# A change to a kernel

A Trainium2 kernel in Tile for eight cores. Each change is traced through the code before it is run; then its result is given, and at the end why.

## The inputs

From the reference program:

~~~python
kernel_name = 'mk_seq_postln_d1_jaxref_r4_168f1f'
_drawn_inputs = setup_float32
def setup_float32(seed: int=0):
    np.random.seed(seed)
    _w = jnp.asarray
    def _L0_attn_setup():
        import jax, jax.numpy as jnp
        import numpy as np
        EMBED_DIM = 256
        NUM_HEADS = 16
        HEAD_DIM = EMBED_DIM // NUM_HEADS
        def _kernel_exp(x):
            return jnp.exp(x - jnp.max(x, axis=-1, keepdims=True))
        key = jax.random.key(0)
        ks = jax.random.split(key, 9)
        s = 1.0 / np.sqrt(EMBED_DIM)
        inp = {'x': jax.random.normal(ks[0], (4, 2048, EMBED_DIM), dtype=jnp.float32)}
        for i, name in enumerate(['q', 'k', 'v', 'o']):
            inp[f'W{name}'] = jax.random.uniform(ks[1 + 2 * i], (EMBED_DIM, EMBED_DIM), jnp.float32, -s, s)
            inp[f'b{name}'] = jax.random.uniform(ks[2 + 2 * i], (EMBED_DIM,), jnp.float32, -s, s)
        return inp
    _L0_attn_in = _L0_attn_setup()
    def _L0_ffn_setup():
        import jax, jax.numpy as jnp
        import numpy as np
        EPS = 1e-05
        def _quantize(W):
            gamma = jnp.mean(jnp.abs(W))
            return jnp.clip(jnp.round(W / (gamma + EPS)), -1.0, 1.0)
        key = jax.random.key(0)
        k_x, k_w1, k_b1, k_w2, k_b2 = jax.random.split(key, 5)
        n_embd = 256
        d_ff = 4 * n_embd
        B, S = (4, 1024)
        bound1 = 1.0 / np.sqrt(n_embd)
        bound2 = 1.0 / np.sqrt(d_ff)
        x = jax.random.normal(k_x, (B, S, n_embd), dtype=jnp.float32)
        W1 = jax.random.uniform(k_w1, (d_ff, n_embd), jnp.float32, -bound1, bound1)
        b1 = jax.random.uniform(k_b1, (d_ff,), jnp.float32, -bound1, bound1)
        W2 = jax.random.uniform(k_w2, (n_embd, d_ff), jnp.float32, -bound2, bound2)
        b2 = jax.random.uniform(k_b2, (n_embd,), jnp.float32, -bound2, bound2)
        return {'x': x, 'W1': W1, 'b1': b1, 'W2': W2, 'b2': b2}
    _L0_ffn_in = _L0_ffn_setup()
    _d = {'L0_attn_x': _L0_attn_in['x'], 'L0_attn_Wq': _L0_attn_in['Wq'], 'L0_attn_bq': _L0_attn_in['bq'], 'L0_attn_Wk': _L0_attn_in['Wk'], 'L0_attn_bk': _L0_attn_in['bk'], 'L0_attn_Wv': _L0_attn_in['Wv'], 'L0_attn_bv': _L0_attn_in['bv'], 'L0_attn_Wo': _L0_attn_in['Wo'], 'L0_attn_bo': _L0_attn_in['bo'], 'L0_ffn_W1': _L0_ffn_in['W1'], 'L0_ffn_b1': _L0_ffn_in['b1'], 'L0_ffn_W2': _L0_ffn_in['W2'], 'L0_ffn_b2': _L0_ffn_in['b2']}
    _x0 = _d['L0_attn_x']
    _d['L0_attn_x'] = jax.random.normal(jax.random.fold_in(jax.random.key(0), 1), (16, 512, 256), dtype=_x0.dtype)
    del _x0
    return _d
def setup_float32(seed=0):
    import zlib
    import numpy as np
    out = dict(_drawn_inputs(seed))
    spreads = {}
    factors = {'L0_attn_Wq': 8.0,
     'L0_attn_bq': 24.817,
     'L0_attn_Wk': 8.0,
     'L0_attn_bk': 23.091,
     'L0_attn_Wv': 3.863,
     'L0_attn_bv': 2.863,
     'L0_ffn_b1': 21.866,
     'L0_ffn_b2': 64.0}
    for name, (base, spread) in spreads.items():
        noise = np.random.default_rng([zlib.crc32(name.encode()), seed]).standard_normal(out[name].shape)
        drawn = base * np.exp(spread * noise) if base else spread * noise
        out[name] = jnp.asarray(drawn.astype(out[name].dtype))
    for name, factor in factors.items():
        out[name] = (out[name] * factor).astype(out[name].dtype)
    return out
def setup_inputs():
    return {k: jnp.asarray(v).astype(jnp.bfloat16) for k, v in setup_float32(0).items()}
~~~

## The kernel

This version passes the check below.

~~~python
import concourse.bass as bass
from concourse import mybir
from concourse.libnrt import PhysicalAddress, get_dma_mask_from_physical, logical_to_physical_core_id
F32 = mybir.dt.float32
BF16 = mybir.dt.bfloat16
ALU = mybir.AluOpType
ACT = mybir.ActivationFunctionType
AX = mybir.AxisListType
ET = mybir.EngineType
D = 256
DFF = 1024
NB = 2
NT = 4
LN_EPS = 1e-5
W_EPS = 1e-5
DEN_EPS = 1e-6
CHUNKS = [(0, 0, 4), (1, 0, 2), (1, 2, 4)]
def input_shard_spec():
    core = ("core_a", "core_b", "hbm")
    return {"L0_attn_x": (core, None, None), "L0_ffn_W1": (core, None), "L0_ffn_W2": (None, core)}
def kernel(tc, ins, outs):
    nc = tc.nc
    x, out = ins["L0_attn_x"], outs[0]
    out_v = out.rearrange("(c b) (p t) d -> p c b (t d)", b=NB, t=NT)
    import contextlib
    with contextlib.ExitStack() as st:
        const = st.enter_context(tc.tile_pool(name="const", bufs=1))
        wk = st.enter_context(tc.tile_pool(name="wk", bufs=2))
        sm = st.enter_context(tc.tile_pool(name="sm", bufs=4))
        ps_t = st.enter_context(tc.tile_pool(name="ps_t", bufs=2, space=bass.MemoryType.PSUM))
        ps_m = st.enter_context(tc.tile_pool(name="ps_m", bufs=5, space=bass.MemoryType.PSUM))
        ps_k = st.enter_context(tc.tile_pool(name="ps_k", bufs=1, space=bass.MemoryType.PSUM))
        xs = [const.tile([128, NT, D], BF16, name=f"x{b}") for b in range(NB)]
        wn = {k: const.tile([128, 2, D], BF16, name=f"w{k}n") for k in "qkvo"}
        w1n = const.tile([128, D], BF16, name="w1n")
        w2n = const.tile([128, 2, 128], BF16, name="w2n")
        brow = const.tile([128, 512], BF16, name="brow")
        bv_bc = const.tile([128, D], BF16, name="bv_bc")
        bo_bc = const.tile([128, D], BF16, name="bo_bc")
        b2_bc = const.tile([128, D], BF16, name="b2_bc")
        b1_c = const.tile([128, 8], BF16, name="b1_c")
        ident = const.tile([128, 128], BF16, name="ident")
        sel = const.tile([128, 128], BF16, name="sel")
        ones_f = const.tile([128, 128], F32, name="ones_f")
        mask = const.tile([128, 136], BF16, name="mask")
        lneps = const.tile([128, 1], F32, name="lneps")
        b1_f = const.tile([128, 8], F32, name="b1_f")
        recv = const.tile([128, 7, NB, NT, D], BF16, name="recv")
        every = const.tile([128, 8, 512], BF16, name="every")
        grec = const.tile([1, 8, 2], F32, name="grec")
        def wload(eng, k):
            eng.dma_start(out=wn[k][:], in_=ins[f"L0_attn_W{k}"].rearrange("(a p) d -> p a d", p=128))
        nc.vector.memset(ident[:], 0.0)
        nc.vector.memset(brow[:], 0.0)
        nc.vector.memset(sel[:], 0.0)
        nc.vector.memset(sel[0:1, :], 1.0)
        nc.vector.memset(ones_f[:], 1.0)
        nc.vector.memset(lneps[:], LN_EPS)
        nc.sync.dma_start(out=xs[0][:], in_=x[0, :, :].rearrange("(p t) d -> p t d", t=NT))
        wload(nc.scalar, "q")
        wload(nc.sync, "k")
        wload(nc.scalar, "v")
        nc.scalar.preload_act_table_set("natural_log_exp_and_others")
        nc.sync.dma_start(out=w1n[:], in_=ins["L0_ffn_W1"][:, :])
        nc.sync.dma_start(out=w2n[:], in_=ins["L0_ffn_W2"].rearrange("(a p) f -> p a f", p=128))
        nc.gpsimd.affine_select(out=ident[:], in_=ident[:], compare_op=ALU.not_equal, fill=1.0, base=0,
                                pattern=[[-1, 128]], channel_multiplier=1)
        for j, k in enumerate("qk"):
            nc.gpsimd.dma_start(out=brow[0:1, j * D : (j + 1) * D], in_=ins[f"L0_attn_b{k}"][:].unsqueeze(0))
        nc.gpsimd.dma_start(out=bv_bc[:], in_=ins["L0_attn_bv"][:].partition_broadcast(128))
        nc.sync.dma_start(out=xs[1][:], in_=x[1, :, :].rearrange("(p t) d -> p t d", t=NT))
        wload(nc.sync, "o")
        nc.sync.dma_start(out=bo_bc[:], in_=ins["L0_attn_bo"][:].partition_broadcast(128))
        nc.sync.dma_start(out=b2_bc[:], in_=ins["L0_ffn_b2"][:].partition_broadcast(128))
        nc.sync.dma_start(out=b1_c[:], in_=ins["L0_ffn_b1"].rearrange("(c p) -> p c", p=128))
        warm = ps_m.tile([128, 512], F32, name="mm")
        for _ in range(8):
            nc.tensor.matmul(warm[:], brow[:, 0:128], brow[:], start=True, stop=True)
        nc.gpsimd.memset(mask[:], 1.0)
        for sl, pat in ((mask[:, 0:128], [[-16, 8], [0, 16]]), (mask[:, 128:136], [[-16, 8]])):
            nc.gpsimd.affine_select(out=sl, in_=sl, compare_op=ALU.is_ge, fill=0.0, base=0, pattern=pat, channel_multiplier=1)
            neg = [[-s, n] for s, n in pat]
            nc.gpsimd.affine_select(out=sl, in_=sl, compare_op=ALU.is_ge, fill=0.0, base=15, pattern=neg, channel_multiplier=-1)
        nc.gpsimd.tensor_copy(b1_f[:], b1_c[:])
        wT = const.tile([128, 2, 768], BF16, name="wT")
        woT = const.tile([128, 2, D], BF16, name="woT")
        vcopy = lambda o, i: nc.vector.tensor_copy(o, i)
        acopy = lambda o, i: nc.scalar.copy(o, i)
        def tpose_attn(k, dst, copy):
            pt = ps_t.tile([128, 2, D], BF16, name="tp")
            for i in range(2):
                for a in range(2):
                    nc.tensor.transpose(pt[:, i, a * 128 : (a + 1) * 128], wn[k][:, a, i * 128 : (i + 1) * 128], ident[:])
            copy(dst, pt[:])
        xT = [const.tile([128, 2, NT * 128], BF16, name=f"xT{b}") for b in range(NB)]
        def rows_T(src, dst, copy):
            pt = ps_t.tile([128, 2, NT * 128], BF16, name="tp")
            for t in range(NT):
                for i in range(2):
                    nc.tensor.transpose(pt[:, i, t * 128 : (t + 1) * 128], src(t)[:, i * 128 : (i + 1) * 128], ident[:])
            copy(dst, pt[:])
        gs = const.tile([128, 2], F32, name="gs")
        gp = const.tile([1, 2], F32, name="gp")
        gt = const.tile([128, 2], F32, name="gt")
        thr = const.tile([128, 2], F32, name="thr")
        nthr = const.tile([128, 2], F32, name="nthr")
        mine = const.tile([128, 512], BF16, name="mine")
        cc = st.enter_context(tc.collective(replica_groups=[list(range(8))], shared_outs=[recv[:], every[:], grec[:]], sems=2 + len(CHUNKS)))
        def gamma_send():
            nc.vector.tensor_reduce(gs[:, 0:1], w1n[:], AX.X, ALU.add, apply_absolute_value=True)
            nc.vector.tensor_reduce(gs[:, 1:2], w2n[:], AX.XY, ALU.add, apply_absolute_value=True)
            pg = ps_m.tile([128, 512], F32, name="mm")
            nc.tensor.matmul(pg[:, 0:2], ones_f[:], gs[:], start=True, stop=True)
            nc.vector.tensor_copy(gp[:], pg[0:1, 0:2])
            inc = cc.remote_dma_broadcast_einops(grec[:], gp[:], remote_sem=cc.sems[0], repeat="R p f -> S p R f")
            cc.wait_inc(cc.sems[0], inc, acquire=[grec[:]])
        def quant_send():
            pg = ps_m.tile([128, 512], F32, name="mm")
            nc.tensor.matmul(pg[:, 0:16], ones_f[0:1, :], grec[:].rearrange("p r j -> p (r j)"), start=True, stop=True)
            nc.vector.tensor_reduce(gt[:], pg[:, 0:16].rearrange("p (r j) -> p j r", j=2), AX.X, ALU.add)
            nc.vector.tensor_scalar(thr[:], gt[:], 0.5 / (D * DFF), 0.5 * W_EPS, ALU.mult, ALU.add)
            nc.vector.tensor_scalar(nthr[:], thr[:], -1.0, None, ALU.mult)
            wq = const.tile([128, 2, 256], BF16, name="wq")
            for j, w in enumerate((w1n[:], w2n[:].rearrange("p a f -> p (a f)"))):
                a = wk.tile([128, 256], BF16, name="qa")
                nc.vector.tensor_scalar(a[:], w, nthr[:, j : j + 1], -1.0, ALU.is_ge, ALU.add)
                nc.vector.scalar_tensor_tensor(wq[:, j, :], w, thr[:, j : j + 1], a[:], ALU.is_gt, ALU.add)
            pt = ps_t.tile([128, 4, 128], BF16, name="tp")
            for j in range(2):
                for i in range(2):
                    nc.tensor.transpose(pt[:, 2 * j + i, :], wq[:, j, i * 128 : (i + 1) * 128], ident[:])
            acopy(mine[:], pt[:].rearrange("p a f -> p (a f)"))
            inc = cc.remote_dma_broadcast_einops(every[:], mine[:], remote_sem=cc.sems[1], repeat="R p f -> S p R f")
            cc.wait_inc(cc.sems[1], inc, acquire=[every[:]])
        qke = [const.tile([128, NT, 512], BF16, name=f"qke{b}") for b in range(NB)]
        vs = [const.tile([128, NT, 2, 136], BF16, name=f"v{b}") for b in range(NB)]
        for b in range(NB):
            nc.gpsimd.memset(vs[b][:, :, :, 128:136], 1.0)
        xb = [const.tile([128, NT, D], F32, name=f"xb{b}") for b in range(NB)]
        def qkv(b):
            for t in range(NT):
                lhs = [xT[b][:, i, t * 128 : (t + 1) * 128] for i in range(2)]
                pq = ps_m.tile([128, 512], F32, name="mm")
                for i in range(2):
                    nc.tensor.matmul(pq[:], lhs[i], wT[:, i, 0:512], start=(i == 0), stop=False)
                nc.tensor.matmul(pq[:], sel[:], brow[:, 0:512], start=False, stop=True)
                if t % 2 == 0:
                    pv = ps_m.tile([128, 2, D], F32, name="mm")
                for i in range(2):
                    nc.tensor.matmul(pv[:, t % 2, :], lhs[i], wT[:, i, 512:768], start=(i == 0), stop=(i == 1))
                pq3 = pq[:].rearrange("p (h d) -> p h d", d=16)
                mx = sm.tile([128, 32], F32, name="mx")
                nc.vector.tensor_reduce(mx[:], pq3, AX.X, ALU.max)
                qd = wk.tile([128, 32, 16], BF16, name="qd")
                nc.vector.tensor_tensor(qd[:], pq3, mx[:].unsqueeze(2).broadcast_to([128, 32, 16]), ALU.subtract)
                nc.scalar.activation(qke[b][:, t, :], qd[:].rearrange("p h d -> p (h d)"), ACT.Exp)
                if t % 2 == 1:
                    vr = wk.tile([128, 2, D], BF16, name="vr")
                    acopy(vr[:], pv[:])
                    nc.gpsimd.tensor_tensor(vs[b][:, t - 1 : t + 1, :, 0:128], vr[:].rearrange("p t (h d) -> p t h d", d=128),
                                            bv_bc[:].rearrange("p (h d) -> p h d", d=128).unsqueeze(1).broadcast_to([128, 2, 2, 128]), ALU.add)
        x1 = [const.tile([128, NT, D], BF16, name=f"x1_{b}") for b in range(NB)]
        x1b = [const.tile([128, NT, D], F32, name=f"x1b{b}") for b in range(NB)]
        x1T = [const.tile([128, 2, NT * 128], BF16, name=f"x1T{b}") for b in range(NB)]
        def ln(z, dst, t0, n, tag):
            mv = sm.tile([128, n, 2], F32, name=f"mv{tag}")
            for j in range(n):
                bs = sm.tile([128, 6], F32, name="bs")
                nc.vector.bn_stats(bs[:], z[:, j, :])
                nc.vector.bn_aggr(mv[:, j, :], bs[:])
            rs = sm.tile([128, n], F32, name=f"rs{tag}")
            nc.scalar.activation(rs[:], mv[:, :, 1], ACT.Ln, bias=lneps[:])
            nc.scalar.activation(rs[:], rs[:], ACT.Exp, scale=-0.5)
            for j in range(n):
                nc.vector.tensor_scalar(dst(t0 + j), z[:, j, :], mv[:, j, 0:1], rs[:, j : j + 1], ALU.subtract, ALU.mult)
        def attn(b):
            nc.gpsimd.tensor_tensor(xb[b][:], xs[b][:], bo_bc[:].unsqueeze(1).broadcast_to([128, NT, D]), ALU.add)
            qT = wk.tile([128, 2, NT * 128], BF16, name="qT")
            rows_T(lambda t: qke[b][:, t, 0:D], qT[:], acopy)
            pk = ps_k.tile([128, 2, 136], F32, name="kv")
            for h in range(2):
                for t in range(NT):
                    nc.tensor.matmul(pk[:, h, :], qke[b][:, t, D + h * 128 : D + (h + 1) * 128], vs[b][:, t, h, :], start=(t == 0), stop=(t == NT - 1))
            kvx = wk.tile([128, 2, 136], BF16, name="kvx")
            nc.vector.tensor_tensor(kvx[:], pk[:], mask[:].unsqueeze(1).broadcast_to([128, 2, 136]), ALU.mult)
            pd = ps_m.tile([128, NT, 16], F32, name="mm")
            for t in range(NT):
                for h in range(2):
                    nc.tensor.matmul(pd[:, t, 8 * h : 8 * h + 8], qT[:, h, t * 128 : (t + 1) * 128], kvx[:, h, 128:136], start=True, stop=True)
            rd = sm.tile([128, NT * 16], F32, name="rd")
            nc.vector.tensor_scalar(rd[:], pd[:].rearrange("p t h -> p (t h)"), DEN_EPS, None, ALU.add)
            nc.vector.reciprocal(rd[:], rd[:])
            ys = wk.tile([128, NT, D], BF16, name="ys")
            for u in range(2):
                py = ps_m.tile([128, 2, D], F32, name="mm")
                for t in range(2):
                    for h in range(2):
                        nc.tensor.matmul(py[:, t, h * 128 : (h + 1) * 128], qT[:, h, (2 * u + t) * 128 : (2 * u + t + 1) * 128], kvx[:, h, 0:128], start=True, stop=True)
                nc.vector.tensor_tensor(ys[:, 2 * u : 2 * u + 2, :].rearrange("p t (h e) -> p (t h) e", e=16), py[:].rearrange("p t (h e) -> p (t h) e", e=16),
                                        rd[:, 32 * u : 32 * u + 32].unsqueeze(2).broadcast_to([128, 32, 16]), ALU.mult)
            yT = wk.tile([128, 2, NT * 128], BF16, name="yT")
            rows_T(lambda t: ys[:, t, :], yT[:], acopy)
            for u in range(2):
                po = ps_m.tile([128, 2, D], F32, name="mm")
                for t in range(2):
                    for h in range(2):
                        nc.tensor.matmul(po[:, t, :], yT[:, h, (2 * u + t) * 128 : (2 * u + t + 1) * 128], woT[:, h, :], start=(h == 0), stop=(h == 1))
                z = wk.tile([128, 2, D], F32, name="z")
                nc.vector.tensor_tensor(z[:], po[:], xb[b][:, 2 * u : 2 * u + 2, :], ALU.add)
                ln(z, lambda t: x1[b][:, t, :], 2 * u, 2, "a")
                nc.gpsimd.tensor_tensor(x1b[b][:, 2 * u : 2 * u + 2, :], x1[b][:, 2 * u : 2 * u + 2, :], b2_bc[:].unsqueeze(1).broadcast_to([128, 2, D]), ALU.add)
            rows_T(lambda t: x1[b][:, t, :], x1T[b][:], acopy)
        yo = [const.tile([128, NT, D], BF16, name=f"yo{b}") for b in range(NB)]
        hT = [const.tile([128, 8, NT * 128], BF16, name=f"hT{b}") for b in range(NB)]
        def ffn(b):
            for c in range(8):
                ph = ps_m.tile([128, NT * 128], F32, name="mm")
                for i in range(2):
                    nc.tensor.matmul(ph[:], every[:, c, i * 128 : (i + 1) * 128], x1T[b][:, i, :], start=(i == 0), stop=(i == 1))
                if c % 4 < 3:
                    nc.scalar.activation(hT[b][:, c, :], ph[:], ACT.Relu, bias=b1_f[:, c : c + 1])
                else:
                    nc.vector.tensor_scalar(hT[b][:, c, :], ph[:], b1_f[:, c : c + 1], 0.0, ALU.add, ALU.max)
            for u in range(2):
                po = ps_m.tile([128, 2, D], F32, name="mm")
                for t in range(2):
                    for c in range(8):
                        nc.tensor.matmul(po[:, t, :], hT[b][:, c, (2 * u + t) * 128 : (2 * u + t + 1) * 128], every[:, c, 256:512], start=(c == 0), stop=(c == 7))
                z = wk.tile([128, 2, D], F32, name="z")
                nc.vector.tensor_tensor(z[:], po[:], x1b[b][:, 2 * u : 2 * u + 2, :], ALU.add)
                ln(z, lambda t: yo[b][:, t, :], 2 * u, 2, "f")
        rows_T(lambda t: xs[0][:, t, :], xT[0][:], vcopy)
        tpose_attn("q", wT[:, :, 0:256], vcopy)
        tpose_attn("k", wT[:, :, 256:512], acopy)
        tpose_attn("v", wT[:, :, 512:768], acopy)
        gamma_send()
        qkv(0)
        quant_send()
        rows_T(lambda t: xs[1][:, t, :], xT[1][:], vcopy)
        tpose_attn("o", woT[:], acopy)
        attn(0)
        qkv(1)
        attn(1)
        ffn(0)
        ffn(1)
        for arm in tc.SwitchCoreId([ET.Pool, ET.SP]):
            node = arm.node_id_4
            first = arm.logical - arm.logical % 8
            rank = arm.logical % 8
            target = logical_to_physical_core_id(first, node, trn_type="TRN2")
            masks = []
            for r in range(1, 8):
                ph = logical_to_physical_core_id(first + r, node, trn_type="TRN2")
                masks.append(get_dma_mask_from_physical(ph, target))
            if rank == 0:
                cc.wait_entry_barrier(synchronizes=[recv[:]])
                for k, (b, t0, t1) in enumerate(CHUNKS):
                    nc.sync.dma_start(out=out_v[:, 0, b, t0 * D : t1 * D], in_=yo[b][:, t0:t1, :].rearrange("p t d -> p (t d)"))
                    cc.wait_inc(cc.sems[2 + k], sum(m.bit_count() for m in masks), acquire=[recv[:, :, b, t0:t1, :]])
                    nc.sync.dma_start(out=out_v[:, 1:8, b, t0 * D : t1 * D], in_=recv[:, :, b, t0:t1, :].rearrange("p c t d -> p c (t d)"))
            else:
                pa = PhysicalAddress.from_phys(target, node_id=node)
                for k, (b, t0, t1) in enumerate(CHUNKS):
                    cc.remote_dma(recv[:, rank - 1, b, t0:t1, :], yo[b][:, t0:t1, :], remote_sem=cc.sems[2 + k],
                                  pid=pa.pnc, routing_id=pa.rid, dma_engine_mask=masks[rank - 1])
~~~

## The check

Each version is built for the chip and then run in the instruction-level simulator with its race detector on. The run must end, and the outputs must be finite and agree with the reference within bounds. A version can fail by a data race, a semaphore race, a deadlock, NaN or inf, wrong values, a read of memory that it has not written, or a refusal by the build. The simulator fills memory that was never written with NaN and refuses most reads of bytes that still belong to an earlier tile. Tile gives a tile its slot at its first write; tiles of one tag take their slots in the order in which the code first writes them, while other ready work may be reordered; a deadlock over slots is found when the kernel is built.

## Change 1, to the kernel above

~~~diff
--- before.py
+++ after.py
@@ -14,7 +14,8 @@
 LN_EPS = 1e-5
 W_EPS = 1e-5
 DEN_EPS = 1e-6
-CHUNKS = [(0, 0, 4), (1, 0, 2), (1, 2, 4)]
+WARM = 6
+CHUNKS = [(0, 0, 2), (0, 2, 4), (1, 0, 2), (1, 2, 3), (1, 3, 4)]
 def input_shard_spec():
     core = ("core_a", "core_b", "hbm")
     return {"L0_attn_x": (core, None, None), "L0_ffn_W1": (core, None), "L0_ffn_W2": (None, core)}
@@ -28,13 +29,15 @@
         wk = st.enter_context(tc.tile_pool(name="wk", bufs=2))
         sm = st.enter_context(tc.tile_pool(name="sm", bufs=4))
         ps_t = st.enter_context(tc.tile_pool(name="ps_t", bufs=2, space=bass.MemoryType.PSUM))
-        ps_m = st.enter_context(tc.tile_pool(name="ps_m", bufs=5, space=bass.MemoryType.PSUM))
+        ps_q = st.enter_context(tc.tile_pool(name="ps_q", bufs=3, space=bass.MemoryType.PSUM))
+        ps_a = st.enter_context(tc.tile_pool(name="ps_a", bufs=2, space=bass.MemoryType.PSUM))
         ps_k = st.enter_context(tc.tile_pool(name="ps_k", bufs=1, space=bass.MemoryType.PSUM))
         xs = [const.tile([128, NT, D], BF16, name=f"x{b}") for b in range(NB)]
         wn = {k: const.tile([128, 2, D], BF16, name=f"w{k}n") for k in "qkvo"}
         w1n = const.tile([128, D], BF16, name="w1n")
         w2n = const.tile([128, 2, 128], BF16, name="w2n")
         brow = const.tile([128, 512], BF16, name="brow")
+        zeros = const.tile([128, 512], BF16, name="zeros")
         bv_bc = const.tile([128, D], BF16, name="bv_bc")
         bo_bc = const.tile([128, D], BF16, name="bo_bc")
         b2_bc = const.tile([128, D], BF16, name="b2_bc")
@@ -42,46 +45,46 @@
         ident = const.tile([128, 128], BF16, name="ident")
         sel = const.tile([128, 128], BF16, name="sel")
         ones_f = const.tile([128, 128], F32, name="ones_f")
-        mask = const.tile([128, 136], BF16, name="mask")
-        lneps = const.tile([128, 1], F32, name="lneps")
+        ones_b = const.tile([128, 1], BF16, name="ones_b")
+        mask = const.tile([128, 128], BF16, name="mask")
+        deneps = const.tile([128, 1], F32, name="deneps")
         b1_f = const.tile([128, 8], F32, name="b1_f")
         recv = const.tile([128, 7, NB, NT, D], BF16, name="recv")
         every = const.tile([128, 8, 512], BF16, name="every")
         grec = const.tile([1, 8, 2], F32, name="grec")
         def wload(eng, k):
             eng.dma_start(out=wn[k][:], in_=ins[f"L0_attn_W{k}"].rearrange("(a p) d -> p a d", p=128))
+        wload(nc.sync, "q")
+        wload(nc.scalar, "k")
+        nc.sync.dma_start(out=xs[0][:], in_=x[0, :, :].rearrange("(p t) d -> p t d", t=NT))
+        wload(nc.scalar, "v")
+        nc.scalar.preload_act_table_set("natural_log_exp_and_others")
+        nc.vector.memset(zeros[:], 0.0)
         nc.vector.memset(ident[:], 0.0)
         nc.vector.memset(brow[:], 0.0)
         nc.vector.memset(sel[:], 0.0)
         nc.vector.memset(sel[0:1, :], 1.0)
         nc.vector.memset(ones_f[:], 1.0)
-        nc.vector.memset(lneps[:], LN_EPS)
-        nc.sync.dma_start(out=xs[0][:], in_=x[0, :, :].rearrange("(p t) d -> p t d", t=NT))
-        wload(nc.scalar, "q")
-        wload(nc.sync, "k")
-        wload(nc.scalar, "v")
-        nc.scalar.preload_act_table_set("natural_log_exp_and_others")
-        nc.sync.dma_start(out=w1n[:], in_=ins["L0_ffn_W1"][:, :])
-        nc.sync.dma_start(out=w2n[:], in_=ins["L0_ffn_W2"].rearrange("(a p) f -> p a f", p=128))
+        nc.vector.memset(ones_b[:], 1.0)
+        nc.vector.memset(deneps[:], DEN_EPS)
         nc.gpsimd.affine_select(out=ident[:], in_=ident[:], compare_op=ALU.not_equal, fill=1.0, base=0,
                                 pattern=[[-1, 128]], channel_multiplier=1)
         for j, k in enumerate("qk"):
-            nc.gpsimd.dma_start(out=brow[0:1, j * D : (j + 1) * D], in_=ins[f"L0_attn_b{k}"][:].unsqueeze(0))
+            nc.sync.dma_start(out=brow[0:1, j * D : (j + 1) * D], in_=ins[f"L0_attn_b{k}"][:].unsqueeze(0))
         nc.gpsimd.dma_start(out=bv_bc[:], in_=ins["L0_attn_bv"][:].partition_broadcast(128))
         nc.sync.dma_start(out=xs[1][:], in_=x[1, :, :].rearrange("(p t) d -> p t d", t=NT))
+        nc.sync.dma_start(out=w1n[:], in_=ins["L0_ffn_W1"][:, :])
+        nc.sync.dma_start(out=w2n[:], in_=ins["L0_ffn_W2"].rearrange("(a p) f -> p a f", p=128))
         wload(nc.sync, "o")
         nc.sync.dma_start(out=bo_bc[:], in_=ins["L0_attn_bo"][:].partition_broadcast(128))
         nc.sync.dma_start(out=b2_bc[:], in_=ins["L0_ffn_b2"][:].partition_broadcast(128))
         nc.sync.dma_start(out=b1_c[:], in_=ins["L0_ffn_b1"].rearrange("(c p) -> p c", p=128))
-        warm = ps_m.tile([128, 512], F32, name="mm")
-        for _ in range(8):
-            nc.tensor.matmul(warm[:], brow[:, 0:128], brow[:], start=True, stop=True)
+        warm = ps_q.tile([128, 512], F32, name="mm")
+        for _ in range(WARM):
+            nc.tensor.matmul(warm[:], zeros[:, 0:128], zeros[:], start=True, stop=True)
         nc.gpsimd.memset(mask[:], 1.0)
-        for sl, pat in ((mask[:, 0:128], [[-16, 8], [0, 16]]), (mask[:, 128:136], [[-16, 8]])):
-            nc.gpsimd.affine_select(out=sl, in_=sl, compare_op=ALU.is_ge, fill=0.0, base=0, pattern=pat, channel_multiplier=1)
-            neg = [[-s, n] for s, n in pat]
-            nc.gpsimd.affine_select(out=sl, in_=sl, compare_op=ALU.is_ge, fill=0.0, base=15, pattern=neg, channel_multiplier=-1)
-        nc.gpsimd.tensor_copy(b1_f[:], b1_c[:])
+        nc.gpsimd.affine_select(out=mask[:], in_=mask[:], compare_op=ALU.is_ge, fill=0.0, base=0, pattern=[[-16, 8], [0, 16]], channel_multiplier=1)
+        nc.gpsimd.affine_select(out=mask[:], in_=mask[:], compare_op=ALU.is_ge, fill=0.0, base=15, pattern=[[16, 8], [0, 16]], channel_multiplier=-1)
         wT = const.tile([128, 2, 768], BF16, name="wT")
         woT = const.tile([128, 2, D], BF16, name="woT")
         vcopy = lambda o, i: nc.vector.tensor_copy(o, i)
@@ -93,12 +96,14 @@
                     nc.tensor.transpose(pt[:, i, a * 128 : (a + 1) * 128], wn[k][:, a, i * 128 : (i + 1) * 128], ident[:])
             copy(dst, pt[:])
         xT = [const.tile([128, 2, NT * 128], BF16, name=f"xT{b}") for b in range(NB)]
-        def rows_T(src, dst, copy):
+        def xTr(b):
             pt = ps_t.tile([128, 2, NT * 128], BF16, name="tp")
-            for t in range(NT):
-                for i in range(2):
-                    nc.tensor.transpose(pt[:, i, t * 128 : (t + 1) * 128], src(t)[:, i * 128 : (i + 1) * 128], ident[:])
-            copy(dst, pt[:])
+            for u in range(2):
+                for t in (2 * u, 2 * u + 1):
+                    for i in range(2):
+                        nc.tensor.transpose(pt[:, i, t * 128 : (t + 1) * 128], xs[b][:, t, i * 128 : (i + 1) * 128], ident[:])
+                cs = slice(u * 256, u * 256 + 256)
+                vcopy(xT[b][:, :, cs], pt[:, :, cs])
         gs = const.tile([128, 2], F32, name="gs")
         gp = const.tile([1, 2], F32, name="gp")
         gt = const.tile([128, 2], F32, name="gt")
@@ -107,15 +112,16 @@
         mine = const.tile([128, 512], BF16, name="mine")
         cc = st.enter_context(tc.collective(replica_groups=[list(range(8))], shared_outs=[recv[:], every[:], grec[:]], sems=2 + len(CHUNKS)))
         def gamma_send():
-            nc.vector.tensor_reduce(gs[:, 0:1], w1n[:], AX.X, ALU.add, apply_absolute_value=True)
-            nc.vector.tensor_reduce(gs[:, 1:2], w2n[:], AX.XY, ALU.add, apply_absolute_value=True)
-            pg = ps_m.tile([128, 512], F32, name="mm")
+            for j, w in enumerate((w1n[:], w2n[:].rearrange("p a f -> p (a f)"))):
+                dump = wk.tile([128, D], BF16, name="dump")
+                nc.scalar.activation(dump[:], w, ACT.Abs, accum_out=gs[:, j : j + 1])
+            pg = ps_a.tile([128, 512], F32, name="at")
             nc.tensor.matmul(pg[:, 0:2], ones_f[:], gs[:], start=True, stop=True)
             nc.vector.tensor_copy(gp[:], pg[0:1, 0:2])
             inc = cc.remote_dma_broadcast_einops(grec[:], gp[:], remote_sem=cc.sems[0], repeat="R p f -> S p R f")
             cc.wait_inc(cc.sems[0], inc, acquire=[grec[:]])
         def quant_send():
-            pg = ps_m.tile([128, 512], F32, name="mm")
+            pg = ps_a.tile([128, 512], F32, name="at")
             nc.tensor.matmul(pg[:, 0:16], ones_f[0:1, :], grec[:].rearrange("p r j -> p (r j)"), start=True, stop=True)
             nc.vector.tensor_reduce(gt[:], pg[:, 0:16].rearrange("p (r j) -> p j r", j=2), AX.X, ALU.add)
             nc.vector.tensor_scalar(thr[:], gt[:], 0.5 / (D * DFF), 0.5 * W_EPS, ALU.mult, ALU.add)
@@ -132,33 +138,47 @@
             acopy(mine[:], pt[:].rearrange("p a f -> p (a f)"))
             inc = cc.remote_dma_broadcast_einops(every[:], mine[:], remote_sem=cc.sems[1], repeat="R p f -> S p R f")
             cc.wait_inc(cc.sems[1], inc, acquire=[every[:]])
-        qke = [const.tile([128, NT, 512], BF16, name=f"qke{b}") for b in range(NB)]
-        vs = [const.tile([128, NT, 2, 136], BF16, name=f"v{b}") for b in range(NB)]
-        for b in range(NB):
-            nc.gpsimd.memset(vs[b][:, :, :, 128:136], 1.0)
+        qkd = [const.tile([128, NT, 512], BF16, name=f"qkd{b}") for b in range(NB)]
+        ke = [const.tile([128, NT, D], BF16, name=f"ke{b}") for b in range(NB)]
+        vs = [const.tile([128, NT, D], BF16, name=f"v{b}") for b in range(NB)]
         xb = [const.tile([128, NT, D], F32, name=f"xb{b}") for b in range(NB)]
+        qT = [const.tile([128, 2, NT * 128], BF16, name=f"qT{b}") for b in range(NB)]
+        qn = [const.tile([128, 2, NT * 128], BF16, name=f"qn{b}") for b in range(NB)]
         def qkv(b):
+            pk = ps_k.tile([128, 258], F32, name="kv")
+            ptq = ps_t.tile([128, 2, NT * 128], BF16, name="tp")
             for t in range(NT):
                 lhs = [xT[b][:, i, t * 128 : (t + 1) * 128] for i in range(2)]
-                pq = ps_m.tile([128, 512], F32, name="mm")
+                pq = ps_q.tile([128, 512], F32, name="mm")
                 for i in range(2):
                     nc.tensor.matmul(pq[:], lhs[i], wT[:, i, 0:512], start=(i == 0), stop=False)
                 nc.tensor.matmul(pq[:], sel[:], brow[:, 0:512], start=False, stop=True)
                 if t % 2 == 0:
-                    pv = ps_m.tile([128, 2, D], F32, name="mm")
+                    pv = ps_q.tile([128, 2, D], F32, name="mm")
                 for i in range(2):
                     nc.tensor.matmul(pv[:, t % 2, :], lhs[i], wT[:, i, 512:768], start=(i == 0), stop=(i == 1))
                 pq3 = pq[:].rearrange("p (h d) -> p h d", d=16)
                 mx = sm.tile([128, 32], F32, name="mx")
                 nc.vector.tensor_reduce(mx[:], pq3, AX.X, ALU.max)
-                qd = wk.tile([128, 32, 16], BF16, name="qd")
-                nc.vector.tensor_tensor(qd[:], pq3, mx[:].unsqueeze(2).broadcast_to([128, 32, 16]), ALU.subtract)
-                nc.scalar.activation(qke[b][:, t, :], qd[:].rearrange("p h d -> p (h d)"), ACT.Exp)
+                nc.vector.tensor_tensor(qkd[b][:, t, :].rearrange("p (h d) -> p h d", d=16), pq3, mx[:].unsqueeze(2).broadcast_to([128, 32, 16]), ALU.subtract)
                 if t % 2 == 1:
+                    u = t // 2
+                    tt = slice(t - 1, t + 1)
                     vr = wk.tile([128, 2, D], BF16, name="vr")
                     acopy(vr[:], pv[:])
-                    nc.gpsimd.tensor_tensor(vs[b][:, t - 1 : t + 1, :, 0:128], vr[:].rearrange("p t (h d) -> p t h d", d=128),
-                                            bv_bc[:].rearrange("p (h d) -> p h d", d=128).unsqueeze(1).broadcast_to([128, 2, 2, 128]), ALU.add)
+                    nc.gpsimd.tensor_tensor(vs[b][:, tt, :], vr[:], bv_bc[:].unsqueeze(1).broadcast_to([128, 2, D]), ALU.add)
+                    nc.scalar.activation(ke[b][:, tt, :], qkd[b][:, tt, D : 2 * D], ACT.Exp)
+                    for j in (t - 1, t):
+                        for h in range(2):
+                            hs = slice(h * 128, h * 128 + 128)
+                            nc.tensor.matmul(pk[:, 256 + h : 257 + h], ke[b][:, j, hs], ones_b[:], start=(j == 0), stop=(j == NT - 1))
+                            nc.tensor.matmul(pk[:, hs], vs[b][:, j, hs], ke[b][:, j, hs], start=(j == 0), stop=(j == NT - 1))
+                    for j in (t - 1, t):
+                        for h in range(2):
+                            nc.tensor.transpose(ptq[:, h, j * 128 : (j + 1) * 128], qkd[b][:, j, h * 128 : (h + 1) * 128], ident[:])
+                    cs = slice(u * 256, u * 256 + 256)
+                    nc.scalar.activation(qT[b][:, :, cs], ptq[:, :, cs], ACT.Exp)
+            return pk
         x1 = [const.tile([128, NT, D], BF16, name=f"x1_{b}") for b in range(NB)]
         x1b = [const.tile([128, NT, D], F32, name=f"x1b{b}") for b in range(NB)]
         x1T = [const.tile([128, 2, NT * 128], BF16, name=f"x1T{b}") for b in range(NB)]
@@ -169,78 +189,81 @@
                 nc.vector.bn_stats(bs[:], z[:, j, :])
                 nc.vector.bn_aggr(mv[:, j, :], bs[:])
             rs = sm.tile([128, n], F32, name=f"rs{tag}")
-            nc.scalar.activation(rs[:], mv[:, :, 1], ACT.Ln, bias=lneps[:])
-            nc.scalar.activation(rs[:], rs[:], ACT.Exp, scale=-0.5)
+            nc.gpsimd.tensor_scalar(rs[:], mv[:, :, 1], LN_EPS, -0.5, ALU.add, ALU.pow)
             for j in range(n):
-                nc.vector.tensor_scalar(dst(t0 + j), z[:, j, :], mv[:, j, 0:1], rs[:, j : j + 1], ALU.subtract, ALU.mult)
-        def attn(b):
-            nc.gpsimd.tensor_tensor(xb[b][:], xs[b][:], bo_bc[:].unsqueeze(1).broadcast_to([128, NT, D]), ALU.add)
-            qT = wk.tile([128, 2, NT * 128], BF16, name="qT")
-            rows_T(lambda t: qke[b][:, t, 0:D], qT[:], acopy)
-            pk = ps_k.tile([128, 2, 136], F32, name="kv")
+                nc.gpsimd.tensor_scalar(dst(t0 + j), z[:, j, :], mv[:, j, 0:1], rs[:, j : j + 1], ALU.subtract, ALU.mult)
+        def attn(b, pk):
+            kden = wk.tile([128, 2, 128], BF16, name="kden")
+            nc.vector.tensor_tensor(kden[:], mask[:].unsqueeze(1).broadcast_to([128, 2, 128]), pk[:, 256:258].unsqueeze(2).broadcast_to([128, 2, 128]), ALU.mult)
+            kvm = wk.tile([128, 2, 128], BF16, name="kvm")
+            nc.vector.tensor_tensor(kvm[:], pk[:, 0:256].rearrange("p (h d) -> p h d", h=2), mask[:].unsqueeze(1).broadcast_to([128, 2, 128]), ALU.mult)
+            pds = []
+            for u in range(2):
+                cs = slice(u * 256, u * 256 + 256)
+                pd = ps_a.tile([128, 2, 256], F32, name="at")
+                for h in range(2):
+                    nc.tensor.matmul(pd[:, h, :], kden[:, h, :], qT[b][:, h, cs], start=True, stop=True)
+                pds.append(pd)
+                rT = wk.tile([128, 2, 256], F32, name="rT")
+                nc.scalar.activation(rT[:], pd[:], ACT.Ln, bias=deneps[:])
+                rTb = wk.tile([128, 2, 256], BF16, name="rTb")
+                nc.scalar.activation(rTb[:], rT[:], ACT.Exp, scale=-1.0)
+                nc.vector.tensor_tensor(qn[b][:, :, cs], qT[b][:, :, cs], rTb[:], ALU.mult)
+            pG = ps_a.tile([128, 2, D], F32, name="at")
             for h in range(2):
-                for t in range(NT):
-                    nc.tensor.matmul(pk[:, h, :], qke[b][:, t, D + h * 128 : D + (h + 1) * 128], vs[b][:, t, h, :], start=(t == 0), stop=(t == NT - 1))
-            kvx = wk.tile([128, 2, 136], BF16, name="kvx")
-            nc.vector.tensor_tensor(kvx[:], pk[:], mask[:].unsqueeze(1).broadcast_to([128, 2, 136]), ALU.mult)
-            pd = ps_m.tile([128, NT, 16], F32, name="mm")
-            for t in range(NT):
-                for h in range(2):
-                    nc.tensor.matmul(pd[:, t, 8 * h : 8 * h + 8], qT[:, h, t * 128 : (t + 1) * 128], kvx[:, h, 128:136], start=True, stop=True)
-            rd = sm.tile([128, NT * 16], F32, name="rd")
-            nc.vector.tensor_scalar(rd[:], pd[:].rearrange("p t h -> p (t h)"), DEN_EPS, None, ALU.add)
-            nc.vector.reciprocal(rd[:], rd[:])
-            ys = wk.tile([128, NT, D], BF16, name="ys")
+                nc.tensor.matmul(pG[:, h, :], kvm[:, h, :], woT[:, h, :], start=True, stop=True)
+            G = wk.tile([128, 2, D], BF16, name="G")
+            vcopy(G[:], pG[:])
             for u in range(2):
-                py = ps_m.tile([128, 2, D], F32, name="mm")
+                po = ps_a.tile([128, 2, D], F32, name="at")
                 for t in range(2):
                     for h in range(2):
-                        nc.tensor.matmul(py[:, t, h * 128 : (h + 1) * 128], qT[:, h, (2 * u + t) * 128 : (2 * u + t + 1) * 128], kvx[:, h, 0:128], start=True, stop=True)
-                nc.vector.tensor_tensor(ys[:, 2 * u : 2 * u + 2, :].rearrange("p t (h e) -> p (t h) e", e=16), py[:].rearrange("p t (h e) -> p (t h) e", e=16),
-                                        rd[:, 32 * u : 32 * u + 32].unsqueeze(2).broadcast_to([128, 32, 16]), ALU.mult)
-            yT = wk.tile([128, 2, NT * 128], BF16, name="yT")
-            rows_T(lambda t: ys[:, t, :], yT[:], acopy)
-            for u in range(2):
-                po = ps_m.tile([128, 2, D], F32, name="mm")
-                for t in range(2):
-                    for h in range(2):
-                        nc.tensor.matmul(po[:, t, :], yT[:, h, (2 * u + t) * 128 : (2 * u + t + 1) * 128], woT[:, h, :], start=(h == 0), stop=(h == 1))
+                        nc.tensor.matmul(po[:, t, :], qn[b][:, h, (2 * u + t) * 128 : (2 * u + t + 1) * 128], G[:, h, :], start=(h == 0), stop=(h == 1))
                 z = wk.tile([128, 2, D], F32, name="z")
-                nc.vector.tensor_tensor(z[:], po[:], xb[b][:, 2 * u : 2 * u + 2, :], ALU.add)
+                tt = slice(2 * u, 2 * u + 2)
+                nc.vector.tensor_tensor(z[:], po[:], xb[b][:, tt, :], ALU.add)
                 ln(z, lambda t: x1[b][:, t, :], 2 * u, 2, "a")
-                nc.gpsimd.tensor_tensor(x1b[b][:, 2 * u : 2 * u + 2, :], x1[b][:, 2 * u : 2 * u + 2, :], b2_bc[:].unsqueeze(1).broadcast_to([128, 2, D]), ALU.add)
-            rows_T(lambda t: x1[b][:, t, :], x1T[b][:], acopy)
+                if u == 0:
+                    pt = ps_t.tile([128, 2, NT * 128], BF16, name="tp")
+                for t in (2 * u, 2 * u + 1):
+                    for i in range(2):
+                        nc.tensor.transpose(pt[:, i, t * 128 : (t + 1) * 128], x1[b][:, t, i * 128 : (i + 1) * 128], ident[:])
+                cs = slice(u * 256, u * 256 + 256)
+                acopy(x1T[b][:, :, cs], pt[:, :, cs])
+            nc.gpsimd.tensor_tensor(x1b[b][:], x1[b][:], b2_bc[:].unsqueeze(1).broadcast_to([128, NT, D]), ALU.add)
         yo = [const.tile([128, NT, D], BF16, name=f"yo{b}") for b in range(NB)]
         hT = [const.tile([128, 8, NT * 128], BF16, name=f"hT{b}") for b in range(NB)]
         def ffn(b):
             for c in range(8):
-                ph = ps_m.tile([128, NT * 128], F32, name="mm")
+                ph = ps_q.tile([128, NT * 128], F32, name="mm")
                 for i in range(2):
                     nc.tensor.matmul(ph[:], every[:, c, i * 128 : (i + 1) * 128], x1T[b][:, i, :], start=(i == 0), stop=(i == 1))
-                if c % 4 < 3:
+                if c % 2 == 0:
                     nc.scalar.activation(hT[b][:, c, :], ph[:], ACT.Relu, bias=b1_f[:, c : c + 1])
                 else:
                     nc.vector.tensor_scalar(hT[b][:, c, :], ph[:], b1_f[:, c : c + 1], 0.0, ALU.add, ALU.max)
-            for u in range(2):
-                po = ps_m.tile([128, 2, D], F32, name="mm")
-                for t in range(2):
-                    for c in range(8):
-                        nc.tensor.matmul(po[:, t, :], hT[b][:, c, (2 * u + t) * 128 : (2 * u + t + 1) * 128], every[:, c, 256:512], start=(c == 0), stop=(c == 7))
-                z = wk.tile([128, 2, D], F32, name="z")
-                nc.vector.tensor_tensor(z[:], po[:], x1b[b][:, 2 * u : 2 * u + 2, :], ALU.add)
-                ln(z, lambda t: yo[b][:, t, :], 2 * u, 2, "f")
-        rows_T(lambda t: xs[0][:, t, :], xT[0][:], vcopy)
+            for t in range(NT):
+                po = ps_a.tile([128, 1, D], F32, name="at")
+                for c in range(8):
+                    nc.tensor.matmul(po[:, 0, :], hT[b][:, c, t * 128 : (t + 1) * 128], every[:, c, 256:512], start=(c == 0), stop=(c == 7))
+                z = wk.tile([128, 1, D], F32, name="z2")
+                nc.vector.tensor_tensor(z[:], po[:], x1b[b][:, t : t + 1, :], ALU.add)
+                ln(z, lambda t: yo[b][:, t, :], t, 1, "f")
         tpose_attn("q", wT[:, :, 0:256], vcopy)
         tpose_attn("k", wT[:, :, 256:512], acopy)
+        xTr(0)
         tpose_attn("v", wT[:, :, 512:768], acopy)
+        pk0 = qkv(0)
+        xTr(1)
         gamma_send()
-        qkv(0)
+        nc.gpsimd.tensor_tensor(xb[0][:], xs[0][:], bo_bc[:].unsqueeze(1).broadcast_to([128, NT, D]), ALU.add)
+        tpose_attn("o", woT[:], acopy)
         quant_send()
-        rows_T(lambda t: xs[1][:, t, :], xT[1][:], vcopy)
-        tpose_attn("o", woT[:], acopy)
-        attn(0)
-        qkv(1)
-        attn(1)
+        nc.gpsimd.tensor_copy(b1_f[:], b1_c[:])
+        attn(0, pk0)
+        pk1 = qkv(1)
+        nc.gpsimd.tensor_tensor(xb[1][:], xs[1][:], bo_bc[:].unsqueeze(1).broadcast_to([128, NT, D]), ALU.add)
+        attn(1, pk1)
         ffn(0)
         ffn(1)
         for arm in tc.SwitchCoreId([ET.Pool, ET.SP]):
~~~

### Trace

1. Hunks in order.
 - Constants: `WARM = 6`; `CHUNKS` goes from three to five entries; `sems=2 + len(CHUNKS)` becomes 7.
 - Pools: `ps_m` (5) is split into `ps_q` (3, tag "mm") and `ps_a` (2, tag "at").
 - New constants `zeros`, `ones_b`, `deneps`; `mask` shrinks to 128 columns; `lneps` goes.
 - Loads are reordered, and the `brow` DMAs move to sync. Warm-up matmuls use `zeros`. Mask selects are reduced to two.
 - `rows_T` is replaced by `xTr`, with two half copies. `gamma_send` uses ScalarE `Abs` with `accum_out`.
 - `qkv` now allocates `pk` and `ptq`, accumulates K sums and V^T K inside its t loop, and transposes q before the exp.
 - `ln` moves to GpSimd with `pow`.
 - `attn` is rewritten with `kden`, `kvm`, `G`, `qn`. `ffn` works one t at a time. The call order changes.

2. PSUM space. `ps_t`: 2 x 512 bf16 = 2048 B, one bank, times 2. With 3 + 2 + 1 the total is 8 banks of 8. `pk` is 258 x 4 = 1032 B and fits one bank. `pd`, `pG` and `po` in `attn` are 512 fp32, exactly one bank. Space closes.

3. Setup operands. `zeros` is written by `nc.vector.memset(zeros[:], 0.0)` before `warm`. `ones_b`, `deneps` and `ident` are also written before use. The `brow` DMA follows its memset in code, and Tile tracks that write order. Mask: the first select keeps p - 16h >= 0. The second, pattern `[[16, 8], [0, 16]]` with multiplier -1 and base 15, keeps 15 - p + 16h >= 0. These are the same block-diagonal values as the old `neg` pattern gave. `b1_f` is written by `tensor_copy(b1_f[:], b1_c[:])` before `ffn`.

4. Slots of "tp". First writes run: q, k, xT0, v, then `ptq` at t = 1 of `qkv(0)`. `ptq` is drained by the exp at t = 3, then xT1 follows, then o and the quantised weights. In `attn`, `pt` lives over u = 0 and 1 with no other "tp" write between. At most two slots are needed, so there is no cycle.

5. Slots of "mm". `qkv`: pq0, pv01, pq1 fill three slots. pq2 can take pq0's slot, freed by the t = 0 subtraction, and pv23 can take pv01's, freed by `acopy(vr[:], pv[:])` at t = 1, which sits earlier in code. Slots of "at": pd0, pd1, then pG after the `Ln` of pd0, then po after that of pd1. No reader of an old slot depends on a later tile.

6. `pk` accumulation. The writes inside `qkv` are:
 `nc.tensor.matmul(pk[:, 256 + h : 257 + h], ke..., ones_b[:], start=(j == 0), stop=(j == NT - 1))`
 `nc.tensor.matmul(pk[:, hs], vs..., ke..., start=(j == 0), stop=(j == NT - 1))`
 The j loop is outside h, so four groups (256, 0:128, 257, 128:256) are open at once in one bank on all 128 partitions. Does each keep its partial sum? The Trainium skill's "PSUM — Partial Sum Buffer" says a `first_mm` matmul clears the written bits of the whole 2 KiB bank over the quadrants it writes, leaving data alone, and that a later matmul without the flag overwrites where the bit is clear.

7. By hand, t = 1, j = 0.
 - h = 0, column 256, start: bits cleared, bit 256 set.
 - h = 0, columns 0:128, start: all cleared, 0:128 set; 256 is clear.
 - h = 1, column 257, start: all cleared, only 257 set.
 - h = 1, columns 128:256, start: all cleared, only 128:256 set.
 Data of j = 0 is present in all four, but only 128:256 carries bits.

8. j = 1, no start.
 - Column 256: bit clear, so it overwrites and j = 0 is lost.
 - Columns 0:128: clear, overwritten, j = 0 lost.
 - Column 257: clear, overwritten, j = 0 lost.
 - Columns 128:256: bits set, adds.
 At t = 3, j = 2 and j = 3 find every bit set and add. Final: K sums of both halves hold j = 1..3, kv of h = 0 holds j = 1..3, and kv of h = 1 holds j = 0..3. The old code had h outside t with `pk[:, h, :]` and finished one group before starting the next, so it did not meet this.

9. Could another order rescue it? The matmuls are on one engine and write one tile; TensorE completes matmuls in program order by the skill's account. Any order keeping all of j = 0 before j = 1 leaves three of the four groups cleared by a later start. No zero seed plus flagless chain exists either. The fault does not depend on schedule.

10. Size of the effect. `kden` takes `pk[:, 256:258]` and `kvm` takes `pk[:, 0:256]`. For the eight heads of h = 1, the numerator covers 512 tokens and the denominator about 384, so the attention output is scaled by roughly 4/3. For h = 0 both omit 128 tokens, leaving averages over another token set. Wv is enlarged by 3.863, so the attention part is a visible share next to `xs`. LayerNorm removes only a common scale of a row, not this half-dependent one, and the ternary FFN carries the error on. It recurs in both `qkv(0)` and `qkv(1)`, on every core. Nothing becomes NaN: exponentials summed over three tiles stay nonnegative, and `deneps` guards the `Ln`.

11. Algebra of the rest. `pk[:, hs]` is [v, k]; `kvm` as stationary gives `pG` = [k, d] with `woT` rows indexed by v. `kden` as stationary spreads each head's denominator over its 16 rows, matching `qT` rows. `po` = qn^T G. Consistent apart from step 8.

12. Operands. `kden` and `kvm` each take one PSUM input on VectorE. The GpSimd ops in `ln` read `z`, `mv` and `rs`, all SBUF, so the no-PSUM rule holds. Whether GpSimd accepts `ALU.pow` the Trainium skill does not say; some build risk stays. `Abs` is in the preloaded table set. `accum_out` writes fp32 `gs`, both columns, before the `ones_f` matmul.

13. Earlier single-group interleavings: `pv[:, 0, :]` ends with stop before `pv[:, 1, :]` starts; `pd` and `pG` use one matmul per region; `po` completes each t first. Clearing bits under finished data does no harm.

14. Tail. Five chunks use sems 2..6 within 7. Ranges for b = 0 are 0:2, 2:4; for b = 1 they are 0:2, 2:3, 3:4: all of NT on both sides. Each `wait_inc` acquires the slice its own chunk's sends write.

15. Weighing. The certain fault is steps 7 and 8: later starts in `pk`'s bank clear the bits of open groups and the first token tile is overwritten in three of four. On a chip it would yield finite numbers and no error. Lesser risks are the `pow` form and the chance that the bounds are loose enough to hide the change. The forecast is a run that ends with wrong values.

Verdict before the run: it gives wrong values (chance of passing: 6 in 100).

### Result

The version was refused by the build.

~~~text
AssertionError: tensor_scalar on nc.gpsimd: op0=add and op1=pow must each be one of bypass, add, subtract, mult, max, min, is_equal, is_gt, is_ge, is_le, is_lt, the Pool engine's TENSOR_SCALAR op set (neuron-cc: NCC_IXCG966 "Instruction engine check failed (Pool)"; a bit-vector op pair is a Vector-engine-only form there, NCC_IBIR766). not_equal and the bit-vector ops run on nc.vector.tensor_scalar; divide, pow, mod and abs_max on neither engine's tensor_scalar
~~~

## Trying a fix

Step 12 left `ALU.pow` open as a build risk. The message settles it: `op1=pow` is outside the Pool set, and `tensor_scalar` has it on neither Pool nor Vector. The only such line is the `rs` line that the change put into `ln`; its `add` and the later `subtract`, `mult` are in the set. A repair must supply (var + LN_EPS)^-0.5 otherwise: the former `Ln` and `Exp` pair with `lneps` does, and normalisation stays on GpSimd. The build stopped before steps 7 and 8 could show; they hold. Four open groups share one bank and later starts clear earlier bits. One zero matmul over all 258 columns must start the bank, and no group matmul may. Its overlap with every group also keeps it first in the schedule.

~~~diff
--- before.py
+++ after.py
@@ -49,4 +49,5 @@
         mask = const.tile([128, 128], BF16, name="mask")
         deneps = const.tile([128, 1], F32, name="deneps")
+        lneps = const.tile([128, 1], F32, name="lneps")
         b1_f = const.tile([128, 8], F32, name="b1_f")
         recv = const.tile([128, 7, NB, NT, D], BF16, name="recv")
@@ -68,4 +69,5 @@
         nc.vector.memset(ones_b[:], 1.0)
         nc.vector.memset(deneps[:], DEN_EPS)
+        nc.vector.memset(lneps[:], LN_EPS)
         nc.gpsimd.affine_select(out=ident[:], in_=ident[:], compare_op=ALU.not_equal, fill=1.0, base=0,
                                 pattern=[[-1, 128]], channel_multiplier=1)
@@ -147,4 +149,5 @@
         def qkv(b):
             pk = ps_k.tile([128, 258], F32, name="kv")
+            nc.tensor.matmul(pk[:], zeros[:, 0:128], zeros[:, 0:258], start=True, stop=False)
             ptq = ps_t.tile([128, 2, NT * 128], BF16, name="tp")
             for t in range(NT):
@@ -172,6 +175,6 @@
                         for h in range(2):
                             hs = slice(h * 128, h * 128 + 128)
-                            nc.tensor.matmul(pk[:, 256 + h : 257 + h], ke[b][:, j, hs], ones_b[:], start=(j == 0), stop=(j == NT - 1))
-                            nc.tensor.matmul(pk[:, hs], vs[b][:, j, hs], ke[b][:, j, hs], start=(j == 0), stop=(j == NT - 1))
+                            nc.tensor.matmul(pk[:, 256 + h : 257 + h], ke[b][:, j, hs], ones_b[:], start=False, stop=(j == NT - 1))
+                            nc.tensor.matmul(pk[:, hs], vs[b][:, j, hs], ke[b][:, j, hs], start=False, stop=(j == NT - 1))
                     for j in (t - 1, t):
                         for h in range(2):
@@ -190,5 +193,6 @@
                 nc.vector.bn_aggr(mv[:, j, :], bs[:])
             rs = sm.tile([128, n], F32, name=f"rs{tag}")
-            nc.gpsimd.tensor_scalar(rs[:], mv[:, :, 1], LN_EPS, -0.5, ALU.add, ALU.pow)
+            nc.scalar.activation(rs[:], mv[:, :, 1], ACT.Ln, bias=lneps[:])
+            nc.scalar.activation(rs[:], rs[:], ACT.Exp, scale=-0.5)
             for j in range(n):
                 nc.gpsimd.tensor_scalar(dst(t0 + j), z[:, j, :], mv[:, j, 0:1], rs[:, j : j + 1], ALU.subtract, ALU.mult)
~~~

No `pow` remains, and the `Ln` and `Exp` form is the one that passed before. The zero matmul sets all 258 columns' bits once, so all four token tiles add. `lneps` adds 32 bytes per partition, and PSUM stays at 8 banks. Remaining risks are the untested `accum_out` form, the five sends, and bf16 rounding of `rTb` and `G`; they look moderate. Chance of passing: 82 in 100.

The patched version stopped with an error in the simulator.

~~~text
concourse.bass_interp.WorkerFailure: Worker process crashed during simulation: 1 (exit code 1), 2 (exit code 1), 3 (exit code 1), 4 (exit code 1), 5 (exit code 1), 6 (exit code 1), 7 (exit code 1), 8 (exit code 1)
Worker 1 raised RuntimeError: I-308: start=False matmul into kv_241 outside an open accumulation group in that PSUM bank (none started, already stopped, or the data belongs to another group): missing start=True?
(The other workers' errors are in this exception's `raised`, and on stderr.)
~~~

### A second try, on top of the first

The build fault is gone: the `pow` refusal no longer appears. The first patch fell short on the fault behind it, `pk`. The message names `kv_241`, a tile of tag "kv", and a `start=False` matmul outside an open group in its bank. The patched code likely meets that at t = 3: after one zero start, j = 3, h = 0 stops on column 256, and the next line adds into columns 0:128 without a start. Four stops shared one start. A repair must give each of the four groups its own start and stop, and finish it before the next starts, as the passing kernel did in `pk[:, h, :]`. So the zero matmul goes and the sums move behind the t loop, j innermost. A single last stop would rest on a guess about the tracking; this form does not.

~~~diff
--- before.py
+++ after.py
@@ -149,5 +149,4 @@
         def qkv(b):
             pk = ps_k.tile([128, 258], F32, name="kv")
-            nc.tensor.matmul(pk[:], zeros[:, 0:128], zeros[:, 0:258], start=True, stop=False)
             ptq = ps_t.tile([128, 2, NT * 128], BF16, name="tp")
             for t in range(NT):
@@ -174,12 +173,13 @@
                     for j in (t - 1, t):
                         for h in range(2):
-                            hs = slice(h * 128, h * 128 + 128)
-                            nc.tensor.matmul(pk[:, 256 + h : 257 + h], ke[b][:, j, hs], ones_b[:], start=False, stop=(j == NT - 1))
-                            nc.tensor.matmul(pk[:, hs], vs[b][:, j, hs], ke[b][:, j, hs], start=False, stop=(j == NT - 1))
-                    for j in (t - 1, t):
-                        for h in range(2):
                             nc.tensor.transpose(ptq[:, h, j * 128 : (j + 1) * 128], qkd[b][:, j, h * 128 : (h + 1) * 128], ident[:])
                     cs = slice(u * 256, u * 256 + 256)
                     nc.scalar.activation(qT[b][:, :, cs], ptq[:, :, cs], ACT.Exp)
+            for h in range(2):
+                hs = slice(h * 128, h * 128 + 128)
+                for j in range(NT):
+                    nc.tensor.matmul(pk[:, 256 + h : 257 + h], ke[b][:, j, hs], ones_b[:], start=(j == 0), stop=(j == NT - 1))
+                for j in range(NT):
+                    nc.tensor.matmul(pk[:, hs], vs[b][:, j, hs], ke[b][:, j, hs], start=(j == 0), stop=(j == NT - 1))
             return pk
         x1 = [const.tile([128, NT, D], BF16, name=f"x1_{b}") for b in range(NB)]
~~~

Each group now runs start, two middles and stop with no other start between, so its bits stay set until all four token tiles are summed. Later starts clear only bits, and the finished data stays. Space and slots are unchanged. The risk left lies after this point, where the run has not yet been: the collective tail with five chunks, the accuracy of the `Ln` and `Exp` reciprocal, and the bf16 rounding of `G`. Chance of passing: 85 in 100.

The patched version passed the check.

The run confirms that the kernel builds and passes with `Ln` and `Exp` in `ln` and four closed groups in `pk`; it was not run on a chip. The patch cures the fault for the check. It gives up `rs` on GpSimd and the sums of K and of V^T K inside the t loop. Try 1's claim that a zero matmul must start the bank and that "no group matmul may" is false: here there is no zero matmul and each group starts itself. Try 2's "must" is too strong.

## Why change 1 failed

The first message itself gives the rule: Pool's `tensor_scalar` takes both operations from a fixed set. Before the change, `ACT.Ln` with `lneps` and `ACT.Exp` formed the same factor on ScalarE.

A second fault lay in `pk`. A start clears the written bits of its whole bank over the quadrants written, so groups that share them may not each start while another is open. The simulator adds that in this kernel a `start=False` matmul into `pk` needs an open group in its bank. Try 1's four groups, with one shared start and several stops, ran against that second rule; the message does not say at which matmul. The four overlapping starts of the change were never run. Before the change, `pk[:, h, :]` finished one group before the next began, and the patched version does so again.

On a chip. The build refuses this version, so no program exists and nothing reaches a chip.

The trace in hindsight. Step 12 went wrong in weight: it named the right form and left it at "some build risk stays". It checked memory placement and treated the operation as an afterthought. The changed line shows a new pair, `ALU.add` with `ALU.pow`, replacing two ScalarE activations; no printed line of the kernel before the change uses `pow` on any engine.

Step 15 then called this form a lesser risk and forecast a run that ends with wrong values. The build refused the version and nothing ran. A refusal comes before every numerical effect, so it had to be weighed first.

Steps 6 to 8, on four groups open at once in the bank of `pk`, agree with the Trainium skill's "PSUM — Partial Sum Buffer", and their count stands. The size of the effect in step 10 was never measured, because no run executed those lines as the change wrote them.

To carry over. When a change moves arithmetic onto `nc.gpsimd.tensor_scalar`, check both operations against the set that this instruction form accepts, and rank a possible build refusal ahead of any wrong value. A refusal can hide a fault that the trace already found, so mend both.
